# A change to a kernel

A Trainium2 kernel in Tile. Each change is traced through the code before it is run; then its result is given, and at the end why.

## The inputs

From the reference program:

~~~python
kernel_name = 'mk_decoder_postln_d1_seqx_r8_1e11f3'
~~~

The reference program's inputs, by name, type and shape:

~~~text
x: float32 [32, 64, 256]
ctx_512: float32 [32, 64, 64]
L0_attn_memory: float32 [256, 128]
L0_attn_Wq: float32 [1024, 256]
L0_attn_Wk: float32 [1024, 128]
L0_attn_Wv: float32 [1024, 128]
L0_attn_Wo: float32 [256, 1024]
L0_attn_log_beta: float32 [8]
L0_attn_g_state: float32 [256]
L0_attn_b_state: float32 [256]
L0_attn_g_mem: float32 [128]
L0_attn_b_mem: float32 [128]
L0_xattn_Wq: float32 [2048, 256]
L0_xattn_w_kc_q: float32 [16, 128, 192]
L0_xattn_w_kc_kv: float32 [16, 128, 64]
L0_xattn_W_qr: float32 [16, 192, 64]
L0_xattn_W_kr: float32 [16, 64, 64]
L0_xattn_Wo: float32 [256, 2048]
L0_ffn_weight: float32 [256, 256]
L0_ffn_scale_weight: float32 [256]
L0_ffn_bias: float32 [256]
~~~

## The kernel

This version passes the check below.

~~~python
from contextlib import ExitStack
import numpy as np
import concourse.bass as bass
import concourse.tile as tile
from concourse import mybir
from concourse.masks import make_identity
from concourse._compat import with_exitstack
F32 = mybir.dt.float32
AF = mybir.ActivationFunctionType
ALU = mybir.AluOpType
AX = mybir.AxisListType
PSUM = bass.MemoryType.PSUM
P = 128
NT = 2048
D = 256
NPAIR = NT // (2 * P)
H = 8
N = 256
MD = 128
STEPS = 3
NEWTON = 7
XG = 8
DC = 64
EPS = 1e-5
TOP = 8
NS = D + H
SLACK = 1e-3
STREAMS = 3
GUESS = (-0.472, 2.806)
@with_exitstack
def decoder_kernel(ctx: ExitStack, tc: tile.TileContext, t: dict, out: bass.AP):
    nc = tc.nc
    const = ctx.enter_context(tc.tile_pool(name="const", bufs=1))
    ps_s = ctx.enter_context(tc.tile_pool(name="ps_s", bufs=3, space=PSUM))
    ps_t = ctx.enter_context(tc.tile_pool(name="ps_t", bufs=2, space=PSUM))
    ps_m = ctx.enter_context(tc.tile_pool(name="ps_m", bufs=2, space=PSUM))
    ps_o = ctx.enter_context(tc.tile_pool(name="ps_o", bufs=1, space=PSUM))
    nc.scalar.add_instruction(
        mybir.InstLoadActFuncSet(
            name=nc.get_next_instruction_name(), engine=mybir.EngineType.Activation, ins=[], outs=[], act_func_set_id=6
        )
    )
    ident = const.tile([P, P], F32, name="ident")
    make_identity(nc, ident)
    eps = const.tile([P, 1], F32, name="eps")
    nc.gpsimd.memset(eps, EPS)
    one = const.tile([P, 1], F32, name="one")
    nc.gpsimd.memset(one, 1.0)
    first = const.tile([P, 2 * H, TOP], F32, name="first")
    nc.gpsimd.memset(first, 1.0)
    nc.gpsimd.memset(first[:, :, 0:1], 0.0)
    inv_k = const.tile([P, 1, TOP], F32, name="inv_k")
    rsq_k = const.tile([P, 1, TOP], F32, name="rsq_k")
    for k in range(TOP):
        nc.gpsimd.memset(inv_k[:, :, k : k + 1], 1.0 / (k + 1))
        nc.gpsimd.memset(rsq_k[:, :, k : k + 1], float(1.0 / np.sqrt(k + 1)))
    WK = const.tile([P, 2, H, N], F32, name="WK")
    VK = const.tile([P, 2, H, N], F32, name="VK")
    VO = const.tile([P, 2, H, NS], F32, name="VO")
    B = const.tile([P, 2, XG * P], F32, name="B")
    C = const.tile([P, XG, D], F32, name="C")
    fw = const.tile([P, 2, D], F32, name="fw")
    fb = const.tile([P, D], F32, name="fb")
    gb = const.tile([P, 2, 2], F32, name="gb")
    kvr = const.tile([P, NT // P, DC], F32, name="kvr")
    sums = const.tile([P, NPAIR, STEPS, 2, H], F32, name="sums")
    small = ctx.enter_context(tc.tile_pool(name="small", bufs=4))
    def ln_apply(dst, x2, n):
        st = small.tile([P, 2, 6], F32, tag="ln_st", name="ln_st")
        mv = small.tile([P, 2, 2], F32, tag="ln_mv", name="ln_mv")
        rs = small.tile([P, 2], F32, tag="ln_rs", name="ln_rs")
        tt = small.tile([P, 2], F32, tag="ln_tt", name="ln_tt")
        for j in range(n):
            nc.vector.bn_stats(st[:, j, :], x2[:, j, :])
            nc.vector.bn_aggr(mv[:, j, :], st[:, j, :])
        var = mv[:, 0:n, 1]
        rs, tt = rs[:, 0:n], tt[:, 0:n]
        nc.scalar.activation(rs, var, AF.Ln, bias=eps)
        nc.scalar.activation(rs, rs, AF.Exp, scale=-0.5)
        nc.vector.scalar_tensor_tensor(tt, var, EPS, rs, ALU.add, ALU.mult)
        nc.vector.scalar_tensor_tensor(tt, tt, -0.5, rs, ALU.mult, ALU.mult)
        nc.vector.scalar_tensor_tensor(rs, tt, 1.5, rs, ALU.add, ALU.mult)
        for j in range(n):
            nc.vector.tensor_scalar(
                dst[:, j, :], x2[:, j, :], mv[:, j, 0:1], rs[:, j : j + 1], ALU.subtract, ALU.mult
            )
    with tc.tile_pool(name="aprep", bufs=1) as ap1, tc.tile_pool(name="aload", bufs=3) as ap3:
        mem = ap1.tile([P, 2, MD], F32, name="mem")
        nc.sync.dma_start(mem, t["memory"].rearrange("(c p) d -> p c d", p=P))
        gbm = ap1.tile([P, 2], F32, name="gbm")
        nc.sync.dma_start(gbm[:, 0:1], t["g_mem"].rearrange("(p o) -> p o", o=1))
        nc.sync.dma_start(gbm[:, 1:2], t["b_mem"].rearrange("(p o) -> p o", o=1))
        hb = ap1.tile([P, H], F32, name="hb")
        nc.sync.dma_start(hb, t["log_beta"].partition_broadcast(P))
        for c in range(2):
            nc.scalar.dma_start(gb[:, c, 0:1], t["g_state"][c * P : (c + 1) * P].rearrange("(p o) -> p o", o=1))
            nc.scalar.dma_start(gb[:, c, 1:2], t["b_state"][c * P : (c + 1) * P].rearrange("(p o) -> p o", o=1))
        nc.scalar.activation(hb, hb, AF.Exp)
        nc.vector.tensor_scalar_mul(hb, hb, 0.5)
        mz = ap1.tile([P, 2, MD], F32, name="mz")
        ln_apply(mz, mem, 2)
        mnT = ap1.tile([P, N], F32, name="mnT")
        pt = ps_t.tile([P, 4, P], F32, tag="pt", name="pt_mem")
        for c in range(2):
            nc.tensor.transpose(pt[:, c, :], mz[:, c, :], ident)
        nc.vector.tensor_scalar(
            mnT, pt[:, 0:2, :].rearrange("p c n -> p (c n)"), gbm[:, 0:1], gbm[:, 1:2], ALU.mult, ALU.add
        )
        nc.gpsimd.memset(VO[:, :, :, D:NS], 0.0)
        for h in range(H):
            nc.gpsimd.memset(VO[:, :, h, D + h : D + h + 1], 1.0)
            wqv = ap3.tile([P, D + MD], F32, tag="wqv", name=f"wqv{h}")
            wk = ap3.tile([P, MD], F32, tag="wk", name=f"wk{h}")
            wo = ap3.tile([P, D], F32, tag="wo", name=f"wo{h}")
            rows = slice(h * P, (h + 1) * P)
            nc.sync.dma_start(wqv[:, 0:D], t["Wq"][rows, :])
            nc.sync.dma_start(wk, t["Wk"][rows, :])
            nc.sync.dma_start(wqv[:, D : D + MD], t["Wv"][rows, :])
            nc.sync.dma_start(wo, t["WoT"][rows, :])
            pg = ps_s.tile([P, 512], F32, tag="ps", name=f"pg{h}")
            nc.tensor.matmul(pg[:, 0 : D + MD], wk, wqv, start=True, stop=True)
            gp = ap3.tile([P, D + MD], F32, tag="gp", name=f"gp{h}")
            nc.scalar.copy(gp, pg[:, 0 : D + MD])
            pr = ps_m.tile([P, 512], F32, tag="pm", name=f"pr{h}")
            nc.tensor.matmul(pr[:, 0:N], gp[:, D : D + MD], mnT, start=True, stop=True)
            nc.tensor.matmul(pr[:, N : N + D], wqv[:, D : D + MD], wo, start=True, stop=True)
            ru = ap3.tile([P, N + D], F32, tag="ru", name=f"ru{h}")
            nc.scalar.activation(ru[:, 0:N], pr[:, 0:N], AF.Copy, scale=hb[:, h : h + 1])
            nc.scalar.copy(ru[:, N : N + D], pr[:, N : N + D])
            pk = ps_s.tile([P, 2, N], F32, tag="ps", name=f"pk{h}")
            for c in range(2):
                nc.tensor.matmul(pk[:, c, :], gp[:, c * P : (c + 1) * P], mnT, start=True, stop=True)
            nc.vector.tensor_scalar_mul(WK[:, :, h, :], pk, hb[:, h : h + 1])
            for c in range(2):
                last = small.tile([P, 1], F32, tag="last", name="last")
                pv = ps_m.tile([P, 512], F32, tag="pm", name=f"pv{h}_{c}")
                nc.tensor.matmul(pv, mnT[:, c * P : (c + 1) * P], ru, start=True, stop=True)
                nc.scalar.activation(last, pv[:, N - 1 : N], AF.Identity, scale=-1.0, bias=one)
                nc.vector.tensor_scalar(VK[:, c, h, :], pv[:, 0:N], last, None, ALU.add)
                nc.scalar.copy(VO[:, c, h, 0:D], pv[:, N : N + D])
        cs = ap1.tile([P, 2, DC], F32, tag="cs", name="cs")
        kv = ap1.tile([P, NT // P, DC], F32, tag="kv", name="kv")
        nc.gpsimd.dma_start(cs, t["rope"])
        nc.gpsimd.dma_start(kv, t["kv"].rearrange("(i p) d -> p i d", p=P))
        nc.gpsimd.dma_start(fw, t["fwT"].rearrange("(c p) o -> p c o", p=P))
        fs = ap1.tile([P, D], F32, name="fs")
        nc.gpsimd.dma_start(fs, t["fscale"].partition_broadcast(P))
        nc.gpsimd.dma_start(fb, t["fbias"].partition_broadcast(P))
        for c in range(2):
            nc.gpsimd.tensor_mul(fw[:, c, :], fw[:, c, :], fs)
        half = DC // 2
        wide = [P, NT // P, half]
        rot = ap1.tile([P, NT // P, DC], F32, tag="rot", name="rot")
        for a, b in ((0, half), (half, 0)):
            nc.gpsimd.tensor_mul(
                rot[:, :, a : a + half],
                kv[:, :, b : b + half],
                cs[:, 1:2, a : a + half].to_broadcast(wide),
            )
        nc.gpsimd.tensor_mul(kvr, kv, cs[:, 0:1, :].to_broadcast([P, NT // P, DC]))
        nc.gpsimd.tensor_add(kvr, kvr, rot)
    xload = ctx.enter_context(tc.tile_pool(name="xload", bufs=1))
    xp = ctx.enter_context(tc.tile_pool(name="xp", bufs=STREAMS + 1))
    wk2 = ctx.enter_context(tc.tile_pool(name="wk2", bufs=2))
    c4 = ctx.enter_context(tc.tile_pool(name="c4", bufs=4))
    sp = ctx.enter_context(tc.tile_pool(name="sp", bufs=STREAMS * H + 3))
    wp = ctx.enter_context(tc.tile_pool(name="wp", bufs=4))
    rp = ctx.enter_context(tc.tile_pool(name="rp", bufs=4))
    tp = ctx.enter_context(tc.tile_pool(name="tp", bufs=STREAMS))
    def prepare():
        for g in range(XG):
            wq = xload.tile([P, 2, D], F32, tag="xwq", name=f"xwq{g}")
            wc = xload.tile([96, 2, 2, P], F32, tag="xwc", name=f"xwc{g}")
            wr = xload.tile([64, 2, 192], F32, tag="xwr", name=f"xwr{g}")
            wkr = xload.tile([64, 2, DC], F32, tag="xwkr", name=f"xwkr{g}")
            wkv = xload.tile([P, 2, DC], F32, tag="xwkv", name=f"xwkv{g}")
            wo = xload.tile([P, 2, D], F32, tag="xwo", name=f"xwo{g}")
            rows = slice(g * 2 * P, (g + 1) * 2 * P)
            nc.sync.dma_start(wr, t["W_qrT"][g])
            nc.sync.dma_start(wkr, t["W_krT"][g])
            nc.sync.dma_start(wc, t["w_kc_qT"][g])
            nc.sync.dma_start(wq, t["xWq"][rows, :].rearrange("(h k) i -> k h i", k=P))
            nc.sync.dma_start(wkv, t["w_kc_kv"][2 * g : 2 * g + 2].rearrange("h k d -> k h d"))
            nc.sync.dma_start(wo, t["xWoT"][rows, :].rearrange("(h k) o -> k h o", k=P))
            pe = ps_m.tile([P, 512], F32, tag="pm", name=f"pe{g}")
            for h in range(2):
                for c in range(2):
                    at = (2 * h + c) * DC
                    nc.tensor.matmul(
                        pe[0:96, at : at + DC], wr[:, h, c * 96 : (c + 1) * 96], wkr[:, h, :], start=True, stop=True
                    )
            e_sb = xload.tile([96, 4, DC], F32, tag="xe", name=f"xe{g}")
            nc.scalar.copy(e_sb, pe[0:96, 0 : 4 * DC].rearrange("p (a d) -> p a d", d=DC))
            pf = ps_m.tile([P, 512], F32, tag="pm", name=f"pf{g}")
            for h in range(2):
                for c in range(2):
                    nc.tensor.matmul(
                        pf[:, h * DC : (h + 1) * DC], wc[:, h, c, :], e_sb[:, 2 * h + c, :], start=(c == 0), stop=(c == 1)
                    )
            f_sb = xload.tile([P, 2, DC], F32, tag="xf", name=f"xf{g}")
            nc.scalar.copy(f_sb, pf[:, 0 : 2 * DC].rearrange("p (a d) -> p a d", d=DC))
            pb = ps_m.tile([P, 512], F32, tag="pm", name=f"pb{g}")
            for c in range(2):
                for h in range(2):
                    at = (2 * c + h) * DC
                    nc.tensor.matmul(
                        pb[:, at : at + DC], wq[:, h, c * P : (c + 1) * P], f_sb[:, h, :], start=True, stop=True
                    )
            nc.vector.tensor_copy(
                B[:, :, g * P : (g + 1) * P], pb[:, 0 : 2 * P].rearrange("p (c d) -> p c d", d=P)
            )
            pc = ps_m.tile([P, 512], F32, tag="pm", name=f"pc{g}")
            for h in range(2):
                nc.tensor.matmul(pc[h * DC : (h + 1) * DC, 0:D], wkv[:, h, :], wo[:, h, :], start=True, stop=True)
            nc.scalar.copy(C[:, g, :], pc[:, 0:D])
            yield 8
    ROWS = 2 * H
    def row(name):
        return small.tile([P, ROWS], F32, tag=name, name=name)
    def scores(top, at, operands):
        ps = ps_s.tile([P, 2, N], F32, tag="ps", name="ps")
        for k in range(2):
            left, right = operands(k)
            for c in range(2):
                nc.tensor.matmul(ps[:, k, :], left[:, c, :], right[:, c, :], start=(c == 0), stop=(c == 1))
        s = sp.tile([P, 2, N], F32, tag="s", name="s")
        nc.scalar.copy(s, ps)
        for k in range(2):
            nc.vector.max(top[:, at + k, :], s[:, k, :])
        return s
    def guess(top):
        x1 = top[:, :, 0:1]
        y = tp.tile([P, ROWS, TOP], F32, tag="t_y", name="t_y")
        nc.vector.tensor_tensor(y, top, x1.to_broadcast([P, ROWS, TOP]), ALU.subtract)
        y2 = tp.tile([P, ROWS, TOP], F32, tag="t_y2", name="t_y2")
        nc.vector.tensor_mul(y2, y, y)
        m = tp.tile([P, ROWS, TOP], F32, tag="t_m", name="t_m")
        flat = lambda a: a.rearrange("p r k -> p (r k)")
        nc.vector.tensor_tensor_scan(flat(m), flat(first), flat(y), 0.0, ALU.mult, ALU.add)
        q = tp.tile([P, ROWS, TOP], F32, tag="t_q", name="t_q")
        nc.vector.tensor_tensor_scan(flat(q), flat(first), flat(y2), 0.0, ALU.mult, ALU.add)
        yield 0.8
        c1 = y2
        nc.vector.tensor_tensor(c1, m, inv_k.to_broadcast([P, ROWS, TOP]), ALU.mult)
        nc.vector.tensor_mul(m, m, c1)
        nc.vector.tensor_sub(m, m, q)
        nc.vector.tensor_scalar(m, m, 1.0, 1e-12, ALU.add, ALU.max)
        nc.scalar.activation(m, m, AF.Ln)
        nc.scalar.activation(m, m, AF.Exp, scale=0.5)
        yield 1.6
        nc.vector.tensor_tensor(m, m, rsq_k.to_broadcast([P, ROWS, TOP]), ALU.mult)
        nc.vector.tensor_sub(m, c1, m)
        nc.vector.tensor_tensor(m, m, y, ALU.min)
        tau = small.tile([P, ROWS, 1], F32, tag="tau8", name="tau8")
        nc.vector.tensor_reduce(tau, m, AX.X, ALU.max)
        d = row("d8")
        nc.vector.tensor_sub(d, y[:, :, TOP - 1], tau[:, :, 0])
        e = row("e8")
        nc.vector.tensor_scalar(e, d, GUESS[1], GUESS[0], ALU.mult, ALU.add)
        nc.vector.scalar_tensor_tensor(e, e, 0.0, d, ALU.max, ALU.mult)
        a = row("a0")
        nc.vector.scalar_tensor_tensor(a, tau[:, :, 0], -1.0, e, ALU.mult, ALU.subtract)
        yield 1.6
        return a
    def evaluate(s, bias, st):
        for j in range(2):
            for hp in range(H // 2):
                r = rp.tile([P, N, 2], F32, tag="r", name="r")
                for k in range(2):
                    at = j * H + 2 * hp + k
                    nc.scalar.activation(r[:, :, k], s[j][hp][:, k, :], AF.Relu, bias=bias[:, at : at + 1])
                nc.vector.bn_stats(st[:, j * (H // 2) + hp, :], r.rearrange("p n k -> p (n k)"))
                yield 0.8
    def norm(st):
        mean, m2 = st[:, :, 1:5:3], st[:, :, 2:6:3]
        f = small.tile([P, ROWS // 2, 2], F32, tag="f", name="f")
        nc.vector.scalar_tensor_tensor(f, mean, float(N), mean, ALU.mult, ALU.mult)
        nc.vector.tensor_add(f, f, m2)
        return mean, f
    def pairs(a):
        return a.rearrange("p (a k) -> p a k", k=2)
    def slope(mean, f, a):
        g = row("g")
        nc.vector.tensor_mul(pairs(g), mean, pairs(a))
        nc.vector.reciprocal(g, g)
        nc.vector.tensor_mul(pairs(g), f, pairs(g))
        lf = row("lf")
        nc.scalar.activation(pairs(lf), f, AF.Ln)
        e = row("e")
        nc.vector.scalar_tensor_tensor(e, lf, -1.0 / (2 * N), g, ALU.mult, ALU.mult)
        return g, e
    def threshold(s, top):
        x1 = top[:, :, 0]
        a = yield from guess(top)
        b = row("b")
        nc.vector.tensor_sub(b, a, x1)
        st = small.tile([P, ROWS // 2, 6], F32, tag="st", name="st")
        yield from evaluate(s, b, st)
        mean, f = norm(st)
        g0, e0 = slope(mean, f, a)
        yield 0.7
        ex = row("ex")
        nc.scalar.activation(ex, e0, AF.Exp)
        a1 = row("a1")
        nc.vector.tensor_mul(a1, a, ex)
        b = row("b")
        nc.vector.tensor_sub(b, a1, x1)
        w = row("w")
        nc.vector.scalar_tensor_tensor(w, e0, 1e-20, g0, ALU.add, ALU.mult)
        nc.vector.reciprocal(w, w)
        yield 0.7
        st = small.tile([P, ROWS // 2, 6], F32, tag="st", name="st")
        yield from evaluate(s, b, st)
        mean, f = norm(st)
        g1, e1 = slope(mean, f, a1)
        yield 0.7
        c = row("c")
        nc.vector.tensor_sub(c, g0, g1)
        nc.vector.tensor_mul(c, c, w)
        nc.vector.scalar_tensor_tensor(c, c, 0.5, e1, ALU.mult, ALU.mult)
        nc.vector.tensor_scalar(c, c, 0.5, -0.5, ALU.min, ALU.max)
        nc.vector.scalar_tensor_tensor(c, c, 1.0, e1, ALU.subtract, ALU.mult)
        h = row("h")
        nc.vector.scalar_tensor_tensor(h, c, 0.5, c, ALU.mult, ALU.mult)
        nc.vector.tensor_sub(h, h, c)
        nc.vector.scalar_tensor_tensor(h, h, 1.0, a1, ALU.add, ALU.mult)
        b = row("b")
        nc.vector.tensor_sub(b, h, x1)
        yield 1.4
        return b
    def threshold_long(s, top):
        x1 = top[:, :, 0]
        b = row("b")
        nc.vector.tensor_scalar(b, x1, -1.0, 1.0, ALU.mult, ALU.add)
        for it in range(NEWTON):
            st = small.tile([P, ROWS // 2, 6], F32, tag="st", name="st")
            yield from evaluate(s, b, st)
            mean, f = norm(st)
            d = row("d")
            rm = row("rm")
            nc.vector.reciprocal(pairs(rm), mean)
            if it == NEWTON - 1:
                nc.vector.tensor_scalar(pairs(d), f, 1.0, 0.5, ALU.subtract, ALU.mult)
            else:
                nc.scalar.activation(pairs(d), f, AF.Ln)
                nc.scalar.activation(d, d, AF.Exp, scale=0.5)
                nc.vector.tensor_sub(pairs(d), f, pairs(d))
            nc.vector.scalar_tensor_tensor(d, d, -1.0 / N, rm, ALU.mult, ALU.mult)
            new = row("b")
            nc.vector.tensor_add(new, b, d)
            b = new
            yield 1.0
        return b
    def weights(s, b, at):
        wT = wp.tile([P, 2, 2, P], F32, tag="wT", name="wT")
        for k in range(2):
            nc.vector.tensor_scalar(s[:, k, :], s[:, k, :], b[:, at + k : at + k + 1], 0.0, ALU.add, ALU.max)
        pt = ps_t.tile([P, 4, P], F32, tag="pt", name="pt_w")
        for k in range(2):
            for c in range(2):
                nc.tensor.transpose(pt[:, 2 * k + c, :], s[:, k, c * P : (c + 1) * P], ident)
        nc.scalar.activation(wT.rearrange("p h c n -> p (h c) n"), pt, AF.Square)
        return wT
    def transpose_pair(x2, name):
        pt = ps_t.tile([P, 4, P], F32, tag="pt", name=name)
        for c in range(2):
            for j in range(2):
                nc.tensor.transpose(pt[:, 2 * c + j, :], x2[:, j, c * P : (c + 1) * P], ident)
        return pt.rearrange("p (c j) n -> p c (j n)", c=2)
    def cross_tile(i, j, xT, y):
        kvd = wk2.tile([P, 2, DC], F32, tag="kvd", name="kvd")
        nc.gpsimd.tensor_copy(kvd, kvr[:, i : i + 1, :].to_broadcast([P, 2, DC]))
        bd = wk2.tile([P, 2, P], F32, tag="bd", name="bd")
        nc.gpsimd.memset(bd, 0.0)
        pt = ps_t.tile([P, 4, P], F32, tag="pt", name="pt_kv")
        nc.tensor.transpose(pt[:, 0, :], kvd.rearrange("p a d -> p (a d)"), ident)
        for a in range(2):
            rows = slice(a * DC, (a + 1) * DC)
            nc.vector.tensor_copy(bd[rows, :, rows], pt[rows, 0, :].rearrange("p (b l) -> p b l", b=2))
        pt = ps_t.tile([P, 4, P], F32, tag="pt", name="pt_bd")
        for b in range(2):
            nc.tensor.transpose(pt[:, b, :], bd[:, b, :], ident)
        kvbd = wk2.tile([P, 2, P], F32, tag="kvbd", name="kvbd")
        nc.scalar.copy(kvbd, pt[:, 0:2, :])
        yT = c4.tile([P, XG, P], F32, tag="c4", name="yT")
        for g in range(2):
            ps = ps_m.tile([P, 4, P], F32, tag="pm", name="py")
            for k in range(4):
                at = (4 * g + k) * P
                for c in range(2):
                    nc.tensor.matmul(
                        ps[:, k, :], B[:, c, at : at + P], xT[:, c, j * P : (j + 1) * P], start=(c == 0), stop=(c == 1)
                    )
            nc.scalar.copy(yT[:, 4 * g : 4 * g + 4, :], ps)
        e = c4.tile([P, 2 * XG, DC], F32, tag="c4", name="e")
        for g in range(2):
            ps = ps_m.tile([P, 4, P], F32, tag="pm", name="px")
            for k in range(4):
                for b in range(2):
                    rows = slice(b * DC, (b + 1) * DC)
                    nc.tensor.matmul(
                        ps[rows, k, :],
                        yT[:, 4 * g + k, rows],
                        bd[:, b, :],
                        start=True,
                        stop=True,
                    )
            psv = ps.rearrange("p k (h l) -> p (k h) l", h=2)
            mx = small.tile([P, 8, 1], F32, tag="xmx", name="xmx")
            nc.vector.tensor_reduce(mx, psv, AX.X, ALU.max)
            nc.vector.tensor_tensor(e[:, 8 * g : 8 * g + 8, :], psv, mx.to_broadcast([P, 8, DC]), ALU.subtract)
        nc.scalar.activation(e, e, AF.Exp)
        sm = small.tile([P, 2 * XG, 1], F32, tag="xsm", name="xsm")
        nc.vector.tensor_reduce(sm, e, AX.X, ALU.add)
        nc.vector.reciprocal(sm, sm)
        nc.gpsimd.tensor_mul(e, e, sm.to_broadcast([P, 2 * XG, DC]))
        yield 6
        ef = e.rearrange("p h l -> p (h l)")
        eT = c4.tile([P, XG, P], F32, tag="c4", name="eT")
        for g in range(2):
            pt = ps_t.tile([P, 4, P], F32, tag="pt", name="pt_e")
            for k in range(4):
                at = (4 * g + k) * P
                nc.tensor.transpose(pt[:, k, :], ef[:, at : at + P], ident)
            nc.scalar.copy(eT[:, 4 * g : 4 * g + 4, :], pt)
        cT = c4.tile([P, XG, P], F32, tag="c4", name="cT")
        for b in range(2):
            cols = slice(b * DC, (b + 1) * DC)
            pc = ps_m.tile([P, XG, DC], F32, tag="pm", name="pctx")
            nc.tensor.matmul(pc, kvbd[:, b, :], eT[:, :, cols], start=True, stop=True)
            nc.vector.tensor_copy(cT[:, :, cols], pc)
        po = ps_m.tile([P, D], F32, tag="pm", name="po_x")
        for g in range(XG):
            nc.tensor.matmul(po, cT[:, g, :], C[:, g, :], start=(g == 0), stop=(g == XG - 1))
        nc.vector.tensor_add(y[:, j, :], po, y[:, j, :])
        yield 6
    xv = t["x"].rearrange("(q j p) d -> q p j d", j=2, p=P)
    ov = out.rearrange("(q j p) d -> q p j d", j=2, p=P)
    HP = H // 2
    ITEMS = [(j, hp) for j in range(2) for hp in range(HP)]
    def pair(q, find):
        y = xp.tile([P, 2, D], F32, tag="x", name=f"x{q}")
        nc.sync.dma_start(y, xv[q])
        z = wk2.tile([P, 2, D], F32, tag="z", name=f"z{q}")
        ln_apply(z, y, 2)
        pt = transpose_pair(z, f"pt_z{q}")
        zT = wk2.tile([P, 2, 2 * P], F32, tag="xT", name=f"zT{q}")
        for c in range(2):
            nc.vector.tensor_scalar(zT[:, c, :], pt[:, c, :], gb[:, c, 0:1], gb[:, c, 1:2], ALU.mult, ALU.add)
        yield 4
        s = [[None] * HP, [None] * HP]
        top = tp.tile([P, ROWS, TOP], F32, tag="top", name="top")
        for j, hp in ITEMS:
            s[j][hp] = scores(
                top, j * H + 2 * hp, lambda k: (zT[:, :, j * P : (j + 1) * P], WK[:, :, 2 * hp + k, :])
            )
            yield 1.8
        for step in range(STEPS):
            b = yield from find(s, top)
            top = tp.tile([P, ROWS, TOP], F32, tag="top", name="top")
            ready = []
            po = None
            for n in range(len(ITEMS) + 1):
                if n < len(ITEMS):
                    j, hp = ITEMS[n]
                    ready.append(weights(s[j][hp], b, j * H + 2 * hp))
                if n == 0:
                    continue
                j, hp = ITEMS[n - 1]
                wT = ready.pop(0)
                if step < STEPS - 1:
                    s[j][hp] = scores(top, j * H + 2 * hp, lambda k: (wT[:, k], VK[:, :, 2 * hp + k, :]))
                    nc.gpsimd.tensor_copy(sums[:, q, step, j, 2 * hp : 2 * hp + 2], s[j][hp][:, :, N - 1])
                else:
                    if hp == 0:
                        po = ps_o.tile([P, NS], F32, tag="po", name="po_a")
                    for k in range(2):
                        for c in range(2):
                            nc.tensor.matmul(
                                po,
                                wT[:, k, c, :],
                                VO[:, c, 2 * hp + k, :],
                                start=(hp == 0 and k == 0 and c == 0),
                                stop=(hp == HP - 1 and k == 1 and c == 1),
                            )
                    if hp == HP - 1:
                        nc.vector.tensor_add(y[:, j, :], po[:, 0:D], y[:, j, :])
                        nc.vector.tensor_copy(sums[:, q, step, j, :], po[:, D:NS])
                yield 2.2
        ln_apply(y, y, 2)
        yield 2
        pt = transpose_pair(y, f"pt_x1{q}")
        xT = wk2.tile([P, 2, 2 * P], F32, tag="xT", name=f"x1T{q}")
        nc.scalar.copy(xT, pt)
        yield 2
        for j in range(2):
            yield from cross_tile(2 * q + j, j, xT, y)
        ln_apply(y, y, 2)
        yield 2
        pt = transpose_pair(y, f"pt_x2{q}")
        xT = wk2.tile([P, 2, 2 * P], F32, tag="xT", name=f"x2T{q}")
        nc.scalar.copy(xT, pt)
        for j in range(2):
            nc.gpsimd.tensor_add(y[:, j, :], y[:, j, :], fb)
            po = ps_m.tile([P, D], F32, tag="pm", name="po_f")
            for c in range(2):
                nc.tensor.matmul(po, xT[:, c, j * P : (j + 1) * P], fw[:, c, :], start=(c == 0), stop=(c == 1))
            nc.vector.tensor_add(y[:, j, :], po, y[:, j, :])
        o = wk2.tile([P, 2, D], F32, tag="z", name=f"o{q}")
        ln_apply(o, y, 2)
        nc.sync.dma_start(ov[q], o)
        yield 4
    def run(find, others):
        queue = list(range(NPAIR))
        running = [[18.0 * i, i, pair(queue.pop(0), find)] for i in range(STREAMS)]
        running += [[0.0, STREAMS + i, g] for i, g in enumerate(others)]
        while running:
            turn = min(running)
            try:
                turn[0] += next(turn[2])
            except StopIteration:
                if queue and turn[1] < STREAMS:
                    turn[2] = pair(queue.pop(0), find)
                else:
                    running.remove(turn)
    run(threshold, [prepare()])
    flat = sums.rearrange("p q s j h -> p (q s j h)")
    far = tp.tile([P, NPAIR * STEPS * ROWS], F32, tag="far", name="far", bufs=1)
    good = small.tile([P, 1], F32, tag="good", name="good")
    nc.vector.tensor_scalar(far, flat, 1.0 - SLACK, None, ALU.is_ge)
    nc.vector.scalar_tensor_tensor(far, flat, 1.0 + SLACK, far, ALU.is_le, ALU.mult)
    nc.vector.tensor_reduce(good, far, AX.X, ALU.add)
    pn = ps_m.tile([1, 1], F32, tag="pm", name="pn")
    nc.tensor.matmul(pn, good, one, start=True, stop=True)
    off = small.tile([1, 1], mybir.dt.int32, tag="off", name="off")
    nc.vector.tensor_scalar(off, pn, P * NPAIR * STEPS * ROWS - 0.5, None, ALU.is_le)
    again = nc.values_load(off[0:1, 0:1], min_val=0, max_val=1, skip_runtime_bounds_check_because="a comparison's result")
    with tc.If(again > 0):
        run(threshold_long, [])
def _arrays(a):
    f = np.ascontiguousarray
    xg = XG
    inv = (1.0 / np.float32(10000.0) ** (np.arange(0, DC, 2, dtype=np.float32) / np.float32(DC))).astype(np.float32)
    ang = np.arange(64, dtype=np.float32)[:, None] * inv[None, :]
    cos = np.repeat(np.cos(ang), 2, axis=-1)
    sin = np.repeat(np.sin(ang), 2, axis=-1)
    sin = np.concatenate([-sin[:, : DC // 2], sin[:, DC // 2 :]], axis=-1)
    rope = np.tile(np.stack([cos, sin], axis=1), (2, 1, 1)).astype(np.float32)
    return {
        "x": f(a["x"]).reshape(NT, D),
        "kv": f(a["ctx_512"]).reshape(NT, DC),
        "memory": f(a["L0_attn_memory"]),
        "Wq": f(a["L0_attn_Wq"]),
        "Wk": f(a["L0_attn_Wk"]),
        "Wv": f(a["L0_attn_Wv"]),
        "WoT": f(a["L0_attn_Wo"].T),
        "log_beta": f(a["L0_attn_log_beta"]),
        "g_state": f(a["L0_attn_g_state"]),
        "b_state": f(a["L0_attn_b_state"]),
        "g_mem": f(a["L0_attn_g_mem"]),
        "b_mem": f(a["L0_attn_b_mem"]),
        "xWq": f(a["L0_xattn_Wq"]),
        "w_kc_qT": f(a["L0_xattn_w_kc_q"].reshape(xg, 2, P, 2, 96).transpose(0, 4, 1, 3, 2)),
        "w_kc_kv": f(a["L0_xattn_w_kc_kv"]),
        "W_qrT": f(a["L0_xattn_W_qr"].reshape(xg, 2, 192, DC).transpose(0, 3, 1, 2)),
        "W_krT": f(a["L0_xattn_W_kr"].reshape(xg, 2, DC, DC).transpose(0, 3, 1, 2)),
        "xWoT": f(a["L0_xattn_Wo"].T),
        "fwT": f(a["L0_ffn_weight"].T),
        "fscale": f(a["L0_ffn_scale_weight"]),
        "fbias": f(a["L0_ffn_bias"]),
        "rope": f(rope),
    }
def kernel(**inputs):
    import concourse.bacc as _bacc
    from concourse.bass_utils import run_bass_kernel_spmd as _run
    nc = _bacc.Bacc("TRN2", target_bir_lowering=False, num_devices=1)
    arrays, args = {}, {}
    for name, a in _arrays({k: np.asarray(v) for k, v in inputs.items()}).items():
        arrays[f"in_{name}_dram"] = a
        args[name] = nc.dram_tensor(f"in_{name}_dram", a.shape, mybir.dt.from_np(a.dtype), kind="ExternalInput").ap()
    out = nc.dram_tensor("out_0_dram", (NT, D), F32, kind="ExternalOutput").ap()
    with tile.TileContext(nc) as tc:
        decoder_kernel(tc, args, out)
    r = _run(nc, [arrays], core_ids=[0])
    return np.asarray(r.results[0]["out_0_dram"]).reshape(32, 64, D)
~~~

## The check

Each version is built for the chip and then run in the instruction-level simulator with its race detector on. The run must end, and the outputs must be finite and agree with the reference within bounds. A version can fail by a data race, a semaphore race, a deadlock, NaN or inf, wrong values, a read of memory that it has not written, or a refusal by the build. The simulator fills memory that was never written with NaN and refuses most reads of bytes that still belong to an earlier tile. Tile gives a tile its slot at its first write; tiles of one tag take their slots in the order in which the code first writes them, while other ready work may be reordered; a deadlock over slots is found when the kernel is built.

## Change 1, to the kernel above

~~~diff
--- before.py
+++ after.py
@@ -18,7 +18,7 @@
 N = 256
 MD = 128
 STEPS = 3
-NEWTON = 7
+NEWTON = 10
 XG = 8
 DC = 64
 EPS = 1e-5
@@ -26,6 +26,8 @@
 NS = D + H
 SLACK = 1e-3
 STREAMS = 3
+OFFSET = 60.0
+SPREAD = 5.0
 GUESS = (-0.472, 2.806)
 @with_exitstack
 def decoder_kernel(ctx: ExitStack, tc: tile.TileContext, t: dict, out: bass.AP):
@@ -160,9 +162,9 @@
         nc.gpsimd.tensor_mul(kvr, kv, cs[:, 0:1, :].to_broadcast([P, NT // P, DC]))
         nc.gpsimd.tensor_add(kvr, kvr, rot)
     xload = ctx.enter_context(tc.tile_pool(name="xload", bufs=1))
-    xp = ctx.enter_context(tc.tile_pool(name="xp", bufs=STREAMS + 1))
+    xp = ctx.enter_context(tc.tile_pool(name="xp", bufs=STREAMS + 3))
     wk2 = ctx.enter_context(tc.tile_pool(name="wk2", bufs=2))
-    c4 = ctx.enter_context(tc.tile_pool(name="c4", bufs=4))
+    c4 = ctx.enter_context(tc.tile_pool(name="c4", bufs=3))
     sp = ctx.enter_context(tc.tile_pool(name="sp", bufs=STREAMS * H + 3))
     wp = ctx.enter_context(tc.tile_pool(name="wp", bufs=4))
     rp = ctx.enter_context(tc.tile_pool(name="rp", bufs=4))
@@ -438,7 +440,7 @@
     ov = out.rearrange("(q j p) d -> q p j d", j=2, p=P)
     HP = H // 2
     ITEMS = [(j, hp) for j in range(2) for hp in range(HP)]
-    def pair(q, find):
+    def pair(q, find, after):
         y = xp.tile([P, 2, D], F32, tag="x", name=f"x{q}")
         nc.sync.dma_start(y, xv[q])
         z = wk2.tile([P, 2, D], F32, tag="z", name=f"z{q}")
@@ -487,6 +489,8 @@
                         nc.vector.tensor_add(y[:, j, :], po[:, 0:D], y[:, j, :])
                         nc.vector.tensor_copy(sums[:, q, step, j, :], po[:, D:NS])
                 yield 2.2
+        after.append(rest(q, y))
+    def rest(q, y):
         ln_apply(y, y, 2)
         yield 2
         pt = transpose_pair(y, f"pt_x1{q}")
@@ -512,17 +516,22 @@
         yield 4
     def run(find, others):
         queue = list(range(NPAIR))
-        running = [[18.0 * i, i, pair(queue.pop(0), find)] for i in range(STREAMS)]
-        running += [[0.0, STREAMS + i, g] for i, g in enumerate(others)]
+        done = []
+        running = [[OFFSET * i, i, pair(queue.pop(0), find, done), 1.0] for i in range(STREAMS)]
+        running += [[0.0, STREAMS + i, g, 1.0] for i, g in enumerate(others)]
+        made = 100
         while running:
             turn = min(running)
             try:
-                turn[0] += next(turn[2])
+                turn[0] += next(turn[2]) * turn[3]
             except StopIteration:
                 if queue and turn[1] < STREAMS:
-                    turn[2] = pair(queue.pop(0), find)
+                    turn[2] = pair(queue.pop(0), find, done)
                 else:
                     running.remove(turn)
+            while done:
+                running.append([turn[0], made, done.pop(), SPREAD])
+                made += 1
     run(threshold, [prepare()])
     flat = sums.rearrange("p q s j h -> p (q s j h)")
     far = tp.tile([P, NPAIR * STEPS * ROWS], F32, tag="far", name="far", bufs=1)
~~~

### Trace

1. The diff in order.
- `NEWTON = 10` lengthens `threshold_long` only.
- `OFFSET = 60.0` and `SPREAD = 5.0` are new Python constants.
- Pool `xp` (tag `x`) goes from 4 to 6 slots, and pool `c4` (tag `c4`) from 4 to 3.
- `pair` takes `after` and ends with `after.append(rest(q, y))`. The tail (layer norm, `cross_tile`, final product, store) becomes generator `rest`, touching tags `x`, `xT`, `z`, `pt`, `pm`, `c4`.
- `run` starts streams at 0, 60 and 120, replaces a finished pair at once, and adds each `rest` as an extra turn whose yields count five times.

2. Space. An `x` tile is 2*256*4 = 2048 B, so two more cost 4096 B. A `c4` tile is 8*128*4 = 4096 B, so one fewer returns 4096 B. The net change per partition is zero.

3. Names. `rest(q, y)` uses `transpose_pair`, `cross_tile`, `fw`, `fb`, `ov`, all in the enclosing scope. `y` is the same tile that `pair` filled. `rest` is defined before `run` is called. `done` is drained after every turn, the finishing one included. All 8 tails are therefore created, and none is lost when its stream turn is removed.

4. Length of one `pair` in scheduler units. Start: 4. Scores: 8*1.8 = 14.4. `guess`: 0.8+1.6+1.6 = 4. Each `evaluate`: 8*0.8 = 6.4. `threshold` in all: 4+6.4+0.7+0.7+6.4+0.7+1.4 = 20.3. Item loop: 8 yields of 2.2 = 17.6. Three steps: 3*37.9 = 113.7. Total: 132.1.

5. Starts of the pairs: q0 at 0, q1 at 60, q2 at 120, q3 at 132.1, q4 at 192.1, q5 at 252.1, q6 at 264.2, q7 at 324.2. Tails start at t0 = 132.1 (q0), 192.1 (q1), 252.1 (q2), 264.2 (q3), 324.2 (q4), and so on.

6. Inside a tail, offsets from t0 after the factor 5:
- 0: `ln_apply`.
- 10: `x1T` written.
- 20: first half of `cross_tile` j=0; 50: its second half.
- 80: first half of j=1, the last reader of `x1T`; 110: its second half.
- 140: `ln_apply`.
- 150: `x2T`, `po_f`, `o`, the last use of `y`.
- 170: end.

7. Does `c4` with 3 slots close a cycle? Windows in which `e` is held are (t0+20, t0+50) and (t0+80, t0+110). At 284.2, q1 and q2 hold an `e` (from 272.1 to 302.1) while q3 writes `yT` and then `e`. That needs `e`, `e`, `yT` and one more. The first write of `e` is the `tensor_tensor` on `psv`. Both `px` products, filling the two `pm` slots, can read all of `yT` before it, so `yT` can be released and its slot reused. For `eT`, both `pt_e` groups fit the two `pt` slots, so `e` can be released before the first copy. For `cT`, both `pctx` products fit `pm` likewise. At most three `e` overlap (again at 344.2 and 476.3). Three slots are tight, but this tag alone does not block.

8. How many `x` tiles are live in code order? `y` lives from the load in `pair` to the tail's `ln_apply(o, y, 2)` at t0+150. For q0 that last use is at 132.1+150 = 282.1. At 264.2 the stream that ran q3 ends and immediately calls `pair(queue.pop(0), ...)` with q6. Unfinished then: tails q0, q1, q2, q3 and pairs q4, q5, plus the new q6. That is y0 to y6, seven tiles, against `bufs=STREAMS + 3` = 6. The load `nc.sync.dma_start(y, xv[q])` for y6 must wait for one release.

9. Could a release happen by running later ready work? The earliest finisher is q0. y0's remaining work contains `nc.vector.tensor_add(y[:, j, :], po, y[:, j, :])`, where `po` is a product reading `x2T0`. `x2T0` is tag `xT` in `wk2`, and is first written at 282.1 in code order. Before it in the same tag stands zT6, written in the first segment of pair q6 at 264.2. Tiles of one tag are first written in code order, so x2T0 cannot precede zT6. zT6 needs `pt_z6`, which needs z6, which needs y6. The ring is: y6 waits for y0's slot, y0 for x2T0, x2T0 for zT6, zT6 for y6.

10. Can another y be freed instead? y1 ends at 192.1+150 = 342.1, y2 at 402.1, y3 at 414.2, y4 and y5 later. Each of these tails must also write its own `x2T`, behind zT6 in tag `xT`. All six holders are blocked by the same order, so no schedule escapes. The tag `z` gives a second such edge: o0 comes after z6.

11. A further ring, independent of `x`, in tag `xT` with 2 slots. x1T2 is written at 262.1 and last read at 332.1; x1T3 at 274.2, last read at 344.2. x2T0 at 282.1 finds both held. The last reader of x1T2 is `py` of q2, j=1, a `pm` tile. Earlier in `pm` order stands `po_f` of q0, whose product reads x2T0. So x2T0 waits for x1T2, whose reader waits behind `po_f`, which waits for x2T0. This also closes.

12. Did the old form have this? There each stream ran its tail before taking a new pair, so at most three `y` were live in four slots and each stream held at most one long-lived `xT`. The new overlap comes from `rest` turns counting separately from the streams.

13. `NEWTON = 10` sits under `tc.If(again > 0)`. `mean` and `f` at the final iteration use `it == NEWTON - 1`, which adapts. The branch's instructions are still built, with its own call of `run`, but the main call meets its fault earlier.

14. Weighing. No wrong operand, no missing producer and no growth of space appears. The slot ring over `x` and `xT` at pair q6 is certain from the counts (seven live tiles in six slots, with the releasing work ordered behind the waiting pair), and the `xT`/`pm` ring backs it. The build's slot allocation is expected to find no instruction able to proceed and to report a deadlock before anything is simulated.

Verdict before the run: it deadlocks (chance of passing: 4 in 100).

### Result

The version deadlocked.

~~~text
DeadlockException: Deadlock detected!
Tile x6_5379 (needed by I-5380, InstDMACopy from kernel.py::445) is waiting for a slot of tag 'x' of pool 'xp' (bufs=6); all of that tag's slots are held by x0_468, x1_1171, x2_2037, x3_2246, x4_3632, x5_5144.
Tile kvd_5996 (needed by I-5997, InstTensorCopy from kernel.py::374) is waiting for a slot of tag 'kvd' (without tag= or offset=, a tile's tag is its name) of pool 'wk2' (bufs=2); all of that tag's slots are held by kvd_5583, kvd_5647.
Tile bd_5998 (needed by I-5999, InstMemset from kernel.py::376) is waiting for a slot of tag 'bd' (without tag= or offset=, a tile's tag is its name) of pool 'wk2' (bufs=2); all of that tag's slots are held by bd_5585, bd_5649.
If the tiles on a line above must be live at the same time, raise bufs= for their tag or give some of them another tag.
  line 591, in kernel: with tile.TileContext(nc) as tc:
~~~

## Trying a fix

Steps 8 to 10 found this: `x6_5379` is y6, waiting at the load, and `x0_468` to `x5_5144` are the six holders in `xp`. Step 11's `xT` crowding needs the same cure. The `kvd` and `bd` lines show later tails stalled too.

~~~diff
--- before.py
+++ after.py
@@ -28,5 +28,5 @@
 STREAMS = 3
 OFFSET = 60.0
-SPREAD = 5.0
+SPREAD = 2.35
 GUESS = (-0.472, 2.806)
 @with_exitstack
@@ -163,5 +163,5 @@
         nc.gpsimd.tensor_add(kvr, kvr, rot)
     xload = ctx.enter_context(tc.tile_pool(name="xload", bufs=1))
-    xp = ctx.enter_context(tc.tile_pool(name="xp", bufs=STREAMS + 3))
+    xp = ctx.enter_context(tc.tile_pool(name="xp", bufs=STREAMS + 2))
     wk2 = ctx.enter_context(tc.tile_pool(name="wk2", bufs=2))
     c4 = ctx.enter_context(tc.tile_pool(name="c4", bufs=3))
@@ -447,5 +447,5 @@
         ln_apply(z, y, 2)
         pt = transpose_pair(z, f"pt_z{q}")
-        zT = wk2.tile([P, 2, 2 * P], F32, tag="xT", name=f"zT{q}")
+        zT = wk2.tile([P, 2, 2 * P], F32, tag="xT", name=f"zT{q}", bufs=3)
         for c in range(2):
             nc.vector.tensor_scalar(zT[:, c, :], pt[:, c, :], gb[:, c, 0:1], gb[:, c, 1:2], ALU.mult, ALU.add)
@@ -495,5 +495,5 @@
         yield 2
         pt = transpose_pair(y, f"pt_x1{q}")
-        xT = wk2.tile([P, 2, 2 * P], F32, tag="xT", name=f"x1T{q}")
+        xT = wk2.tile([P, 2, 2 * P], F32, tag="xT", name=f"x1T{q}", bufs=3)
         nc.scalar.copy(xT, pt)
         yield 2
@@ -503,5 +503,5 @@
         yield 2
         pt = transpose_pair(y, f"pt_x2{q}")
-        xT = wk2.tile([P, 2, 2 * P], F32, tag="xT", name=f"x2T{q}")
+        xT = wk2.tile([P, 2, 2 * P], F32, tag="xT", name=f"x2T{q}", bufs=3)
         nc.scalar.copy(xT, pt)
         for j in range(2):
~~~

At 2.35, `y` ends at t0+70.5, so y1 is finished at 262.6, before q6 loads at 264.2; five `x` tiles suffice. `xT` peaks at three: x1T3 comes at 268.9, after zT5's last read at 268.7. At most two `e` and two `kvbd` overlap. The 2048 bytes taken from `xp` pay for the third `xT` slot. The single `po` slot still overlaps for q2 and q3, but q2 can finish first. The small margin at 268.7 is the main risk. Chance of passing: 88 in 100.

The patched version passed the check.

The pass confirms that the slot deadlock is gone; the patched version was not run on a chip. The patch cures the fault for the check by ending tails sooner, and keeps tails apart from the streams. It gives up part of the spreading, 2.35 in place of 5.0, and one `x` slot. The third `xT` slot was not tested alone, so its need is not proven.

## Why change 1 failed

The rule that decides it is given with the check: tiles of one tag are first written in the order of the code. A new unit's tile that waits for a slot holds back the unit's tiles that are made from it. Each of these in turn holds back every later tile of its own tag, and those can include tiles that older work needs to release the slot.

On a chip. The build stops while the instructions are being ordered, so no program exists and nothing reaches a chip.

The trace in hindsight. The forecast was right, and steps 8 and 9 decided it. The result settles step 10 as well, since no other holder was freed. Step 11's second ring follows from the code, but the message does not show it, and no run tested it alone. In the patched version the times that it rests on are gone: tails are shorter and `xT` has three slots. The trace did not foresee the `kvd` and `bd` lines; step 1's list of the tail's tags leaves out `kvd`, `bd` and `kvbd`.

Step 7 is wrong that both `pt_e` groups fit the two `pt` slots, and so that `c4` with three slots does not block at `SPREAD = 5.0`. At 284.2 the `kvbd` tiles of q1 and q2 hold both slots of their tag until their `pctx` products. The `pt_bd` of q3 must wait to be copied into a third `kvbd`, so it keeps one `pt` slot. The other slot goes to the first `pt_e` group, whose copy needs a `c4` slot for `eT`, while three `e` hold all of them and none can be read in full without the second group. By the code this is a further ring, which a fourth `c4` slot would open; no run tested it. Step 7 also leaves out the overlap of three `e` at 416.3. The patched version keeps three slots, but at most two `e` and two `kvbd` overlap.

To carry over. When a scheduler change lets tails of old work run beside newly started work, tabulate by emission time how many tiles of each tag are live at each first write in that tag. Where they exceed the slots, check whether the release of every holder needs a tile that is ordered, in some tag, behind one that depends on the waiting tile.
